# A change to a kernel

A Trainium2 kernel in raw Bass. Each change is traced through the code before it is run; then its result is given, and at the end why.

## The inputs

From the reference program:

~~~python
kernel_name = 'mk_adj_preln_d1_adj_r2_e0acf6'
_drawn_inputs = setup_inputs
def setup_inputs(seed: int=0):
    np.random.seed(seed)
    _w = jnp.asarray
    def _rec_inputs():
        import jax
        import jax.numpy as jnp
        _gk = jax.random.key(seed)
        x = -0.0002928 + 1 * jax.random.normal(jax.random.fold_in(_gk, 1), (8, 1024, 256), jnp.float32)
        _w = (1.0 + jnp.arange(1024, dtype=jnp.float32)) ** (-0.5)
        _w = _w / _w.mean()
        _pij = jnp.clip(0.0078125 * _w[:, None] * _w[None, :], 0.0, 1.0)
        _a = jax.random.uniform(jax.random.fold_in(_gk, 2), (1024, 1024)) < _pij
        _af = _a.astype(jnp.float32)
        adj = _af
        return (x, adj)
    x, adj = _rec_inputs()
    def _L0_gnn_setup():
        import jax, jax.numpy as jnp
        import numpy as np
        B, N, D, H = (4, 1024, 256, 8)
        HD = D // H
        key = jax.random.key(seed)
        ks = jax.random.split(key, 10)
        x = jax.random.normal(ks[0], (B, N, D), dtype=jnp.float32)
        adj = (jax.random.uniform(ks[1], (N, N)) < 0.1).astype(jnp.float32)
        s = 1.0 / np.sqrt(D)
        Wq = jax.random.normal(ks[2], (D, D), dtype=jnp.float32) * s
        Wk = jax.random.normal(ks[3], (D, D), dtype=jnp.float32) * s
        Wv = jax.random.normal(ks[4], (D, D), dtype=jnp.float32) * s
        Wo = jax.random.normal(ks[5], (D, D), dtype=jnp.float32) * s
        bq = jnp.zeros((D,), jnp.float32)
        bk = jnp.zeros((D,), jnp.float32)
        bv = jnp.zeros((D,), jnp.float32)
        bo = jnp.zeros((D,), jnp.float32)
        return {'x': x, 'adj': adj, 'Wq': Wq, 'bq': bq, 'Wk': Wk, 'bk': bk, 'Wv': Wv, 'bv': bv, 'Wo': Wo, 'bo': bo}
    _L0_gnn_all = _L0_gnn_setup()
    _L0_gnn_in = {k: v for k, v in _L0_gnn_all.items() if k in ('Wq', 'bq', 'Wk', 'bk', 'Wv', 'bv', 'Wo', 'bo')}
    del _L0_gnn_all
    return {'x': x, 'adj': adj, 'L0_gnn_Wq': _L0_gnn_in['Wq'], 'L0_gnn_bq': _L0_gnn_in['bq'], 'L0_gnn_Wk': _L0_gnn_in['Wk'], 'L0_gnn_bk': _L0_gnn_in['bk'], 'L0_gnn_Wv': _L0_gnn_in['Wv'], 'L0_gnn_bv': _L0_gnn_in['bv'], 'L0_gnn_Wo': _L0_gnn_in['Wo'], 'L0_gnn_bo': _L0_gnn_in['bo']}
def setup_inputs(seed=0):
    import zlib
    import numpy as np
    out = dict(_drawn_inputs(seed))
    spreads = {'L0_gnn_bq': (0.0, 0.701),
     'L0_gnn_bk': (0.0, 0.8),
     'L0_gnn_bv': (0.0, 0.1),
     'L0_gnn_bo': (0.0, 0.1)}
    factors = {}
    for name, (base, spread) in spreads.items():
        noise = np.random.default_rng([zlib.crc32(name.encode()), seed]).standard_normal(out[name].shape)
        drawn = base * np.exp(spread * noise) if base else spread * noise
        out[name] = jnp.asarray(drawn.astype(out[name].dtype))
    for name, factor in factors.items():
        out[name] = (out[name] * factor).astype(out[name].dtype)
    return out
~~~

## The kernel

This version passes the check below.

~~~python
from contextlib import ExitStack
import concourse.bass as bass
from concourse import mybir
F32 = mybir.dt.float32
F32R = mybir.dt.float32r
ALU = mybir.AluOpType
ACT = mybir.ActivationFunctionType
P = 128
BANK = 512
BATCH, TOKENS, DIM, HEADS = 8, 1024, 256, 8
HEAD_DIM = DIM // HEADS
PARTS = P // HEAD_DIM
PHASES = HEADS // PARTS
TILES = TOKENS // P
DCH = DIM // P
CHUNKS = TOKENS // BANK
UNIT_TILES = 2
UNIT_Q = UNIT_TILES * P
UNIT_ROWS = UNIT_TILES * PARTS
UNITS = TILES // UNIT_TILES
ROWS = UNITS * UNIT_ROWS
BATCH_ROWS = PHASES * ROWS
BATCH_UNITS = PHASES * UNITS
RING = 4
SCORES_AHEAD, MASK_AHEAD, EXP_AHEAD = 4, 3, 2
ACT_COPIES = ()
EPS = 1e-5
MASKED = 1e9
START_MIN = 3.0e38
QK_STEPS = 2 * CHUNKS
V_STEPS = TILES * P // BANK
HT_STEPS = DCH * CHUNKS
PREP_STEPS = HT_STEPS + QK_STEPS + V_STEPS
HEAD_DMAS = 2 * PARTS
SIDE = ({1: ("inv", 0, 0, 1), 3: ("o", 3, 0, 2), 4: ("o", 3, 1, 2), 5: ("qk", 0, 0, 2), 6: ("qk", 0, 1, 2),
         9: ("inv", 0, 0, 1), 10: ("qk", 1, 0, 2), 11: ("qk", 1, 1, 2), 12: ("qk", 2, 0, 2), 13: ("qk", 2, 1, 2),
         14: ("qk", 3, 0, 2), 15: ("qk", 3, 1, 2), 17: ("inv", 0, 0, 1), 18: ("v", 0, 0, 2), 19: ("v", 0, 1, 2),
         20: ("v", 1, 0, 2), 21: ("v", 1, 1, 2), 22: ("ht", 0, 0, 1), 23: ("ht", 1, 0, 1), 25: ("inv", 0, 0, 1),
         26: ("ht", 2, 0, 1), 27: ("ht", 3, 0, 1)},
        {1: ("inv", 0, 0, 1), 2: ("qk", 0, 0, 2), 3: ("qk", 0, 1, 2), 4: ("qk", 1, 0, 2), 5: ("qk", 1, 1, 2),
         6: ("qk", 2, 0, 2), 7: ("qk", 2, 1, 2), 9: ("inv", 0, 0, 1), 10: ("qk", 3, 0, 2), 11: ("qk", 3, 1, 2),
         12: ("o", 0, 0, 2), 13: ("o", 0, 1, 2), 14: ("v", 0, 0, 2), 15: ("v", 0, 1, 2), 17: ("inv", 0, 0, 1),
         18: ("v", 1, 0, 2), 19: ("v", 1, 1, 2), 20: ("o", 1, 0, 2), 21: ("o", 1, 1, 2), 25: ("inv", 0, 0, 1),
         28: ("o", 2, 0, 2), 29: ("o", 2, 1, 2)})
HEAD = 7
NORM_ROW = 2
STATS_SLOT = 8
def side_work(g, i, first, last):
    work = SIDE[g].get(i)
    if work is None:
        return None
    kind = work[0]
    if first and g == 0 and i < HEAD and kind in ("inv", "o"):
        return None
    if last and (kind == "ht" or g == 1 and kind in ("qk", "v")):
        return None
    return work
def gnn_kernel(nc, x, adj, Wq, bq, Wk, bk, Wv, bv, Wo, bo, out):
    SCALE = float(HEAD_DIM) ** -0.5
    x_v = x.rearrange("b (t p) d -> b p t d", p=P)
    out_v = out.rearrange("b (t p) d -> b p t d", p=P)
    adj_v = adj.rearrange("(t p) k -> p t k", p=P)
    with ExitStack() as ctx:
        def sb(name, shape, dt=F32):
            return ctx.enter_context(nc.sbuf_tensor(name, shape, dt))
        def pb(name, shape, dt=F32):
            return ctx.enter_context(nc.psum_tensor(name, shape, dt))
        def sem(name):
            return ctx.enter_context(nc.semaphore(name))
        mask = sb("mask", [P, TILES, TOKENS])
        q_stack = [sb(f"q_stack{g}", [P, PARTS, TOKENS], F32R) for g in range(PHASES)]
        k_stack = [sb(f"k_stack{g}", [P, PARTS, TOKENS], F32R) for g in range(PHASES)]
        rows = sb("rows", [P, RING, TOKENS])
        turned_p = sb("turned_p", [P, PARTS, TILES, UNIT_Q])
        hi = [sb(f"{n}_hi", [P, TOKENS], F32R) for n in "qk"]
        lo = [sb(f"{n}_lo", [P, TOKENS], F32R) for n in "qk"]
        ht = sb("ht", [P, DCH, TOKENS])
        xn = sb("xn", [P, TILES, DIM])
        v = [sb(f"v{g}", [P, TILES, P]) for g in range(PHASES)]
        w = {n: sb(f"w{n}", [P, DCH, DIM]) for n in "qkvo"}
        heads_t = [sb("heads_t0", [P, TOKENS]), sb("heads_t1", [P, 2, UNIT_Q])]
        res = sb("res", [P, 2, UNIT_TILES, DIM])
        inv_wide = sb("inv_wide", [P, UNIT_TILES, PARTS, HEAD_DIM])
        inv_t = sb("inv_t", [P, UNIT_Q])
        ident = sb("ident", [P, P])
        bv_row = sb("bv_row", [P, DIM])
        bo_row = sb("bo_row", [P, DIM])
        bias = {n: sb(f"b{n}_col", [P, PHASES]) for n in "qk"}
        row_min = sb("row_min", [P, RING])
        row_sum = sb("row_sum", [P, 2, UNIT_ROWS])
        row_inv = sb("row_inv", [P, UNIT_ROWS])
        stats = sb("stats", [P, TILES, 6])
        mean_var = sb("mean_var", [P, TILES, 2])
        ln = {n: sb(f"ln_{n}", [P, TILES]) for n in ("neg_mean", "var", "power", "rstd", "t0", "t1", "t2")}
        ps_scores = [pb(f"ps_scores{i}", [P, TOKENS]) for i in range(2)]
        ps_turn = [pb(f"ps_turn{i}", [P, PARTS, P]) for i in range(2)]
        ps_heads = pb("ps_heads", [P, BANK])
        ps_side = pb("ps_side", [P, BANK])
        START = 1
        weights_in = sem("weights_in")
        mask_in = sem("mask_in")
        x_in = sem("x_in")
        res_in = [sem(f"res_in{i}") for i in range(2)]
        stacked = [[sem(f"stacked{g}_{h}") for h in range(PARTS)] for g in range(PHASES)]
        out_stored = sem("out_stored")
        weights_ready = sem("weights_ready")
        mask_ready = sem("mask_ready")
        ident_ready = sem("ident_ready")
        stats_done = sem("stats_done")
        moments_done = sem("moments_done")
        ln_chain = sem("ln_chain")
        normed = sem("normed")
        scores_done = sem("scores_done")
        masked = sem("masked")
        exp_done = sem("exp_done")
        turn_a = sem("turn_a")
        turn_b = sem("turn_b")
        copied_a = sem("copied_a")
        copied_b = sem("copied_b")
        heads_done = sem("heads_done")
        inv_done = sem("inv_done")
        inv_spread = sem("inv_spread")
        inv_turned = sem("inv_turned")
        inv_copied = sem("inv_copied")
        heads_normed = sem("heads_normed")
        ht_turned = sem("ht_turned")
        ht_done = sem("ht_done")
        qk_done = sem("qk_done")
        hi_done = sem("hi_done")
        lo_done = sem("lo_done")
        v_done = sem("v_done")
        v_ready = sem("v_ready")
        o_done = sem("o_done")
        res_ready = sem("res_ready")
        out_ready = sem("out_ready")
        def row(b, g, i):
            return b * BATCH_ROWS + (g * ROWS + i)
        def unit(b, g, u):
            return b * BATCH_UNITS + (g * UNITS + u)
        def ahead(g, i, k):
            return g * ROWS + i + k
        def qk_step(b, g, s):
            return b * (2 * QK_STEPS) + (g * QK_STEPS + s)
        def v_step(b, g, s):
            return b * (2 * V_STEPS) + (g * V_STEPS + s)
        def held(eng, count):
            return count if isinstance(count, int) else eng.snap(eng.to_reg(count))
        def slots(eng, slot, tail):
            def rest_of(b, last):
                for g in range(PHASES):
                    for i in range(HEAD if g == 0 else 0, ROWS):
                        slot(b, g, i, False, last)
            for i in range(HEAD):
                slot(0, 0, i, True, False)
            with eng.Fori(0, BATCH - 1) as b:
                rest_of(b, False)
                for i in range(HEAD):
                    slot(b + 1, 0, i, False, False)
            rest_of(BATCH - 1, True)
            tail()
        block = ctx.enter_context(nc.Block())
        @block.sync
        def _(sp):
            def load_x(b):
                sp.dma_start(xn[:], x_v[b]).then_inc(x_in, 16)
            def load_res(b, u):
                sp.dma_start(res[:, u % 2], x_v[b, :, u * UNIT_TILES:(u + 1) * UNIT_TILES, :]
                             ).then_inc(res_in[u % 2], 16)
            def stack(bg, g, rows_before):
                if rows_before is not None:
                    sp.wait_ge(scores_done, rows_before)
                sp.wait_ge(lo_done, qk_step(bg, g, QK_STEPS - 1) + 1)
                for h in range(PARTS):
                    for dst, parts in ((q_stack[g], (hi[0], lo[0], hi[0], lo[0])),
                                       (k_stack[g], (hi[1], hi[1], lo[1], lo[1]))):
                        for r in range(PARTS):
                            sp.dma_start(dst[r * HEAD_DIM:(r + 1) * HEAD_DIM, h, :].bitcast(F32),
                                         parts[r][h * HEAD_DIM:(h + 1) * HEAD_DIM, :].bitcast(F32)
                                         ).then_inc(stacked[g][h], 16)
            load_x(0)
            for n, src in zip("qkvo", (Wq, Wk, Wv, Wo)):
                sp.dma_start(w[n][:], src.rearrange("(c p) n -> p c n", p=P)).then_inc(weights_in, 16)
            for n, src in zip("qk", (bq, bk)):
                sp.dma_start(bias[n][:], src.rearrange("(g p) -> p g", p=P), allow_slow_non_contiguous=True).then_inc(weights_in, 16)
            for row_t, src in ((bv_row, bv), (bo_row, bo)):
                sp.dma_start(row_t[:], src.partition_broadcast(P)).then_inc(weights_in, 16)
            sp.dma_start(mask[:], adj_v).then_inc(mask_in, 16)
            load_res(0, 0)
            load_res(0, 1)
            stack(0, 0, None)
            sp.wait_ge(ht_turned, HT_STEPS)
            load_x(1)
            def body(b, left):
                stack(b, 1, row(b, 0, 0) + 1)
                if left > 1:
                    sp.wait_ge(ht_turned, b * HT_STEPS + 2 * HT_STEPS)
                    load_x(b + 2)
                if left > 0:
                    stack(b + 1, 0, row(b, 1, 0))
                for u in range(UNITS):
                    sp.wait_ge(out_ready, b * UNITS + (u + 1))
                    sp.dma_start(out_v[b, :, u * UNIT_TILES:(u + 1) * UNIT_TILES, :], res[:, u % 2]
                                 ).then_inc(out_stored, 16)
                    if u + 2 < UNITS or left > 0:
                        sp.wait_ge(out_stored, (b * UNITS + (u + 1)) * 16)
                        load_res(*((b, u + 2) if u + 2 < UNITS else (b + 1, u + 2 - UNITS)))
            with sp.Fori(0, BATCH - 2) as b:
                body(b, 2)
            body(BATCH - 2, 1)
            body(BATCH - 1, 0)
            sp.wait_ge(out_stored, BATCH * UNITS * 16)
        @block.gpsimd
        def _(pool):
            pool.sem_inc(inv_spread, START)
            pool.memset(ident[:], 0.0).then_inc(turn_b, RING)
            pool.wait_ge(turn_b, RING)
            pool.affine_select(out=ident[:], in_=ident[:], compare_op=ALU.not_equal, fill=1.0, base=0,
                               pattern=[[-1, P]], channel_multiplier=1).then_inc(ident_ready, 1)
            pool.memset(ln["power"][:], -0.5).then_inc(ln_chain, 1)
            pool.wait_ge(weights_in, 8 * 16)
            LN_STEPS = 7
            def own():
                pool.wait_ge(ident_ready, 1)
            def norm(b):
                base = b * LN_STEPS + 1
                count = held(pool, b * TILES + TILES)
                own()
                pool.wait_ge(moments_done, count)
                mean, var = mean_var[:, :, 0], mean_var[:, :, 1]
                pool.tensor_scalar(ln["neg_mean"][:], mean, -1.0, None, ALU.mult).then_inc(ln_chain, 1)
                pool.tensor_scalar(ln["var"][:], var, EPS, None, ALU.add).then_inc(ln_chain, 1)
                pool.wait_ge(ln_chain, base + 2)
                pool.tensor_tensor(ln["t0"][:], ln["var"][:], ln["power"][:], ALU.pow).then_inc(ln_chain, 1)
                pool.wait_ge(ln_chain, base + 3)
                pool.tensor_tensor(ln["t1"][:], ln["t0"][:], ln["t0"][:], ALU.mult).then_inc(ln_chain, 1)
                pool.wait_ge(ln_chain, base + 4)
                pool.tensor_tensor(ln["t2"][:], ln["t1"][:], ln["var"][:], ALU.mult).then_inc(ln_chain, 1)
                count = held(pool, base + 5)
                own()
                pool.wait_ge(ln_chain, count)
                pool.tensor_scalar(ln["t1"][:], ln["t2"][:], -0.5, 1.5, ALU.mult, ALU.add).then_inc(ln_chain, 1)
                pool.wait_ge(ln_chain, base + 6)
                pool.tensor_tensor(ln["rstd"][:], ln["t0"][:], ln["t1"][:], ALU.mult).then_inc(ln_chain, 1)
                count = held(pool, base + 7)
                own()
                pool.wait_ge(ln_chain, count)
                for t in range(TILES):
                    pool.tensor_scalar(xn[:, t, :], xn[:, t, :], ln["neg_mean"][:, t:t + 1],
                                       ln["rstd"][:, t:t + 1], ALU.add, ALU.mult).then_inc(normed, 1)
            norm(0)
            def body(b, last):
                for g in range(PHASES):
                    for u in range(UNITS):
                        count = held(pool, unit(b, g, u) + 1)
                        own()
                        pool.wait_ge(inv_done, count)
                        pool.wait_ge(inv_turned, count)
                        pool.tensor_copy(inv_wide[:], row_inv[:].rearrange("p (t h) -> p t h", h=PARTS)
                                         .unsqueeze(3).to_broadcast([P, UNIT_TILES, PARTS, HEAD_DIM])
                                         ).then_inc(inv_spread, 1)
                        if g == 0 and u == 1 and not last:
                            norm(b + 1)
                        if g == 0 and u == 3 or g == 1 and u < UNITS - 1:
                            k = 0 if g == 0 else u + 1
                            pool.wait_ge(res_in[k % 2], (b * (UNITS // 2) + (k // 2 + 1)) * 16)
                            pool.tensor_tensor(res[:, k % 2], res[:, k % 2],
                                               bo_row[:].unsqueeze(1).to_broadcast([P, UNIT_TILES, DIM]),
                                               ALU.add).then_inc(res_ready, 1)
            with pool.Fori(0, BATCH - 1) as b:
                body(b, False)
            body(BATCH - 1, True)
        @block.scalar
        def _(act):
            def exp(m, n):
                act.wait_ge(masked, n + 1)
                u, j = m // UNIT_ROWS, m % UNIT_ROWS
                nc.scalar.activation(rows[:, m % RING, :], rows[:, m % RING, :], ACT.Exp,
                                     bias=row_min[:, m % RING:m % RING + 1], scale=-1.0,
                                     accum_out=row_sum[:, u % 2, j:j + 1]).then_inc(exp_done, 1)
            def copy_a(b, g, i):
                act.wait_ge(turn_a, row(b, g, i) + 1)
                t, h = i // PARTS % UNIT_TILES, i % PARTS
                nc.scalar.activation(turned_p[:, h, 0:PARTS, t * P:(t + 1) * P], ps_turn[0][:], ACT.Copy
                                     ).then_inc(copied_a, 1)
            def copy_b(b, g, i):
                act.wait_ge(turn_b, row(b, g, i) + (RING + 1))
                t, h = i // PARTS % UNIT_TILES, i % PARTS
                nc.scalar.activation(turned_p[:, h, PARTS:TILES, t * P:(t + 1) * P], ps_turn[1][:], ACT.Copy
                                     ).then_inc(copied_b, 1)
            def high_part(b, g, s):
                act.wait_ge(qk_done, qk_step(b, g, s) + 1)
                nc.scalar.activation(hi[s % 2][:, s // 2 * BANK:(s // 2 + 1) * BANK], ps_side[:], ACT.Identity,
                                     bias=bias["qk"[s % 2]][:, g:g + 1]).then_inc(hi_done, 1)
            def copy_ht(b, s):
                act.wait_ge(ht_turned, b * HT_STEPS + (s + 1))
                c, k = s // DCH, s % DCH
                nc.scalar.activation(ht[:, k, c * BANK:(c + 1) * BANK], ps_side[:], ACT.Relu).then_inc(ht_done, 1)
            def copy_inv(turned):
                act.wait_ge(inv_turned, turned + START)
                act.wait_ge(heads_normed, turned - 1 + START)
                nc.scalar.activation(inv_t[:], ps_side[:, 0:UNIT_Q], ACT.Copy).then_inc(inv_copied, 1)
            act.sem_inc(copied_a, START)
            act.wait_ge(weights_ready, 2)
            for s in range(HT_STEPS):
                copy_ht(0, s)
            for s in range(QK_STEPS):
                high_part(0, 0, s)
            for m in range(EXP_AHEAD):
                exp(m, m)
            def slot(b, g, i, first, last):
                m = ahead(g, i, EXP_AHEAD)
                if not (last and m >= BATCH_ROWS):
                    exp(m, row(b, 0, m))
                kind, s, part, parts = side_work(g, i - 1, first, last) or (None, 0, 0, 0)
                if kind == "inv":
                    copy_inv(unit(b, g, i // UNIT_ROWS))
                if kind == "ht":
                    copy_ht(b + 1, s)
                if kind == "qk" and part == parts - 1:
                    if s == 0:
                        for h in range(PARTS):
                            act.wait_ge(stacked[g][h], (b + 1) * (HEAD_DMAS * 16))
                    high_part(*((b, 1) if g == 0 else (b + 1, 0)), s)
                copy_a(b, g, i)
                if i % UNIT_ROWS in ACT_COPIES:
                    copy_b(b, g, i)
            def tail():
                copy_inv(BATCH * BATCH_UNITS)
            slots(act, slot, tail)
        @block.vector
        def _(dve):
            def mask_row(m, n, qt):
                count = held(dve, n + 1)
                dve.wait_ge(mask_ready, 1)
                dve.wait_ge(scores_done, count)
                dve.wait_ge(turn_b, count)
                nc.vector.tensor_tensor_reduce(out=rows[:, m % RING, :], in0=ps_scores[m % 2][:],
                                               in1=mask[:, qt, :], scale=1.0, scalar=START_MIN,
                                               op0=ALU.add, op1=ALU.min,
                                               accum_out=row_min[:, m % RING:m % RING + 1]).then_inc(masked, 1)
            def tile_of(m):
                return m % ROWS // PARTS
            def copy_b(b, g, i):
                dve.wait_ge(turn_b, row(b, g, i) + (RING + 1))
                t, h = i // PARTS % UNIT_TILES, i % PARTS
                nc.vector.tensor_copy(turned_p[:, h, PARTS:TILES, t * P:(t + 1) * P], ps_turn[1][:]
                                      ).then_inc(copied_b, 1)
            def low_part(b, g, s):
                dve.wait_ge(hi_done, qk_step(b, g, s) + 1)
                cols = slice(s // 2 * BANK, (s // 2 + 1) * BANK)
                nc.vector.scalar_tensor_tensor(out=lo[s % 2][:, cols], in0=ps_side[:],
                                               scalar=bias["qk"[s % 2]][:, g:g + 1],
                                               in1=hi[s % 2][:, cols].bitcast(F32),
                                               op0=ALU.add, op1=ALU.subtract).then_inc(lo_done, 1)
            def copy_v(b, g, s):
                dve.wait_ge(v_done, v_step(b, g, s) + 1)
                nc.vector.tensor_tensor(v[g][:, s * PARTS:(s + 1) * PARTS, :],
                                        ps_side[:].rearrange("p (t n) -> p t n", n=P),
                                        bv_row[:, g * P:(g + 1) * P].unsqueeze(1).to_broadcast([P, PARTS, P]),
                                        ALU.add).then_inc(v_ready, 1)
            def moments(b, t):
                if t == 0:
                    dve.wait_ge(x_in, (b + 1) * 16)
                nc.vector.bn_stats(stats[:, t, :], xn[:, t, :]).then_inc(stats_done, 1)
                count = held(dve, b * TILES + (t + 1))
                dve.wait_ge(x_in, 16)
                dve.wait_ge(stats_done, count)
                nc.vector.bn_aggr(mean_var[:, t, :], stats[:, t, :]).then_inc(moments_done, 1)
            def invert(before, u):
                dve.wait_ge(exp_done, before * UNIT_ROWS)
                dve.wait_ge(inv_spread, before - 1 + START)
                nc.vector.reciprocal(row_inv[:], row_sum[:, u % 2, :]).then_inc(inv_done, 1)
            def norm_heads(before, g, u):
                dve.wait_ge(inv_copied, before)
                dve.wait_ge(heads_done, before)
                dst = heads_t[0][:, u * UNIT_Q:(u + 1) * UNIT_Q] if g == 0 else heads_t[1][:, u % 2, :]
                nc.vector.tensor_tensor(dst, ps_heads[:, 0:UNIT_Q], inv_t[:], ALU.mult
                                        ).then_inc(heads_normed, 1)
            def finish(count, u):
                dve.wait_ge(o_done, count)
                dve.wait_ge(res_ready, count)
                nc.vector.tensor_tensor(res[:, u % 2], ps_side[:].rearrange("p (t d) -> p t d", d=DIM),
                                        res[:, u % 2], ALU.add).then_inc(out_ready, 1)
            dve.sem_inc(copied_b, START)
            dve.sem_inc(heads_normed, START)
            for t in range(TILES):
                moments(0, t)
            dve.wait_ge(weights_in, 8 * 16)
            nc.vector.tensor_scalar(w["q"][:], w["q"][:], -SCALE, None, ALU.mult).then_inc(weights_ready, 1)
            nc.vector.tensor_scalar(bias["q"][:], bias["q"][:], -SCALE, None, ALU.mult).then_inc(weights_ready, 1)
            dve.wait_ge(weights_ready, 2)
            for s in range(QK_STEPS):
                low_part(0, 0, s)
            dve.wait_ge(mask_in, 16)
            nc.vector.tensor_scalar(mask[:], mask[:], 1.0, -MASKED, ALU.subtract, ALU.mult).then_inc(mask_ready, 1)
            dve.wait_ge(mask_ready, 1)
            for s in range(V_STEPS):
                copy_v(0, 0, s)
            for m in range(MASK_AHEAD):
                mask_row(m, m, 0)
            def slot(b, g, i, first, last):
                m = ahead(g, i, MASK_AHEAD)
                if not (last and m >= BATCH_ROWS):
                    mask_row(m, row(b, 0, m), tile_of(m))
                kind, s, part, parts = side_work(g, i - 1, first, last) or (None, 0, 0, 0)
                if kind in ("qk", "v") and part == parts - 1:
                    {"qk": low_part, "v": copy_v}[kind](*((b, 1) if g == 0 else (b + 1, 0)), s)
                if kind == "o" and part == parts - 1:
                    finish(b * UNITS + (0 if g == 0 else s + 1), s)
                if g == 0 and STATS_SLOT <= i < STATS_SLOT + TILES and not last:
                    moments(b + 1, i - STATS_SLOT)
                u = i // UNIT_ROWS
                if not (first and i < HEAD):
                    pg, pu = (g, u - 1) if u else (1 - g, UNITS - 1)
                    if i % UNIT_ROWS == 0:
                        invert(unit(b, g, u), pu)
                    if i % UNIT_ROWS == NORM_ROW:
                        norm_heads(unit(b, g, u), pg, pu)
                if i % UNIT_ROWS not in ACT_COPIES:
                    copy_b(b, g, i)
            def tail():
                units = BATCH * BATCH_UNITS
                invert(units, UNITS - 1)
                norm_heads(units, 1, UNITS - 1)
                finish(BATCH * UNITS, UNITS - 1)
            slots(dve, slot, tail)
        @block.tensor
        def _(pe):
            def side_wait(b, g, i, first, last):
                pg, pi = g, i - 1
                while pi >= 0 or pg == 1:
                    if pi < 0:
                        pg, pi = 0, ROWS - 1
                    if side_work(pg, pi, first, last) is not None:
                        break
                    pi -= 1
                if pi < 0:
                    if first:
                        pe.wait_ge(v_ready, V_STEPS)
                    else:
                        pe.wait_ge(out_ready, b * UNITS - 1)
                    return
                kind, s, _, _ = side_work(pg, pi, first, last)
                nb, ng = (b, 1) if pg == 0 else (b + 1, 0)
                if kind == "qk":
                    pe.wait_ge(lo_done, qk_step(nb, ng, s) + 1)
                elif kind == "v":
                    pe.wait_ge(v_ready, v_step(nb, ng, s) + 1)
                elif kind == "ht":
                    pe.wait_ge(ht_done, (b + 1) * HT_STEPS + (s + 1))
                elif kind == "inv":
                    pe.wait_ge(inv_copied, unit(b, pg, pi // UNIT_ROWS))
                else:
                    pe.wait_ge(out_ready, b * UNITS + (0 if pg == 0 else s + 1))
            def scores(m, n, wait_free, fills):
                g, i = m // ROWS % PHASES, m % ROWS
                qt, h = i // PARTS, i % PARTS
                if fills is not None:
                    pe.wait_ge(stacked[g][h], fills * (HEAD_DMAS * 16))
                if wait_free:
                    pe.wait_ge(masked, n - 1)
                for c in range(CHUNKS):
                    mm = nc.tensor.matmul(ps_scores[m % 2][:, c * BANK:(c + 1) * BANK],
                                          q_stack[g][:, h, qt * P:(qt + 1) * P],
                                          k_stack[g][:, h, c * BANK:(c + 1) * BANK], start=True, stop=True)
                mm.then_inc(scores_done, 1)
            def turn(b, g, i, half):
                n = row(b, g, i)
                bank, done, copied = ((ps_turn[0], turn_a, copied_a), (ps_turn[1], turn_b, copied_b))[half]
                if half == 0:
                    pe.wait_ge(exp_done, n + 1)
                pe.wait_ge(copied, n + START)
                for k in range(PARTS):
                    kt = half * PARTS + k
                    tr = nc.tensor.transpose(bank[:, k, :], rows[:, i % RING, kt * P:(kt + 1) * P], ident[:])
                tr.then_inc(done, 1)
            def qk(b, g, s, k):
                n = "qk"[s % 2]
                mm = nc.tensor.matmul(ps_side[:], w[n][:, k, g * P:(g + 1) * P],
                                      ht[:, k, s // 2 * BANK:(s // 2 + 1) * BANK],
                                      start=(k == 0), stop=(k == DCH - 1))
                if k == DCH - 1:
                    mm.then_inc(qk_done, 1)
            def values(g, s, half):
                for t in range(half * 2, half * 2 + 2):
                    tok = slice((s * PARTS + t) * P, (s * PARTS + t + 1) * P)
                    for k in range(DCH):
                        mm = nc.tensor.matmul(ps_side[:, t * P:(t + 1) * P], ht[:, k, tok],
                                              w["v"][:, k, g * P:(g + 1) * P], start=(k == 0), stop=(k == DCH - 1))
                if half == 1:
                    mm.then_inc(v_done, 1)
            def turn_ht(s):
                c, k = s // DCH, s % DCH
                for t in range(PARTS):
                    tr = nc.tensor.transpose(ps_side[:, t * P:(t + 1) * P],
                                             xn[:, c * PARTS + t, k * P:(k + 1) * P], ident[:])
                tr.then_inc(ht_turned, 1)
            def project_out(before, u, half):
                if half == 0:
                    pe.wait_ge(heads_normed, before + START)
                t = half
                q0 = u * UNIT_Q + t * P
                lhs = (heads_t[0][:, q0:q0 + P], heads_t[1][:, u % 2, t * P:(t + 1) * P])
                for g in range(PHASES):
                    mm = nc.tensor.matmul(ps_side[:, t * DIM:(t + 1) * DIM], lhs[g], w["o"][:, g, :],
                                          start=(g == 0), stop=(g == PHASES - 1))
                if half == 1:
                    mm.then_inc(o_done, 1)
            def turn_inv(before):
                pe.wait_ge(inv_spread, before + START)
                for t in range(UNIT_TILES):
                    tr = nc.tensor.transpose(ps_side[:, t * P:(t + 1) * P],
                                             inv_wide[:, t].rearrange("p h d -> p (h d)"), ident[:])
                tr.then_inc(inv_turned, 1)
            def heads(n, before, g, half):
                pe.wait_ge((copied_a, copied_b)[half], n + START)
                if half == 0:
                    pe.wait_ge(heads_normed, before - 1 + START)
                for kt in range(half * PARTS, (half + 1) * PARTS):
                    for h in range(PARTS):
                        mm = nc.tensor.matmul(ps_heads[h * HEAD_DIM:(h + 1) * HEAD_DIM, 0:UNIT_Q],
                                              v[g][:, kt, h * HEAD_DIM:(h + 1) * HEAD_DIM],
                                              turned_p[:, h, kt, :], start=(kt == 0), stop=(kt == TILES - 1))
                if half == 1:
                    mm.then_inc(heads_done, 1)
            pe.sem_inc(inv_turned, START)
            pe.wait_ge(ident_ready, 1)
            pe.wait_ge(normed, TILES)
            for s in range(HT_STEPS):
                if s:
                    pe.wait_ge(ht_done, s)
                turn_ht(s)
            pe.wait_ge(weights_ready, 2)
            pe.wait_ge(ht_done, HT_STEPS)
            for s in range(QK_STEPS):
                if s:
                    pe.wait_ge(lo_done, s)
                for k in range(DCH):
                    qk(0, 0, s, k)
            pe.wait_ge(lo_done, QK_STEPS)
            for s in range(V_STEPS):
                if s:
                    pe.wait_ge(v_ready, s)
                values(0, s, 0)
                values(0, s, 1)
            for m in range(SCORES_AHEAD):
                scores(m, m, m >= 2, 1)
            def slot(b, g, i, first, last):
                n, u = row(b, g, i), i // UNIT_ROWS
                for half in range(2):
                    if i % UNIT_ROWS == 0 and not (first and i == 0):
                        heads(n, unit(b, g, u), g if u else 1 - g, half)
                    turn(b, g, i, half)
                m = ahead(g, i, SCORES_AHEAD)
                if not (last and m >= BATCH_ROWS):
                    if m % ROWS < PARTS:
                        fills = b + (1 if m < BATCH_ROWS else 2)
                    else:
                        fills = None
                    scores(m, row(b, 0, m), True, fills)
                work = side_work(g, i, first, last)
                if work is None:
                    return
                kind, s, part, parts = work
                if part == 0:
                    side_wait(b, g, i, first, last)
                if kind == "inv":
                    turn_inv(unit(b, g, u))
                elif kind == "qk":
                    qk(b, 1 - g, s, part)
                elif kind == "v":
                    values(1 - g, s, part)
                elif kind == "ht":
                    if s == 0:
                        pe.wait_ge(normed, (b + 2) * TILES)
                    turn_ht(s)
                else:
                    project_out(unit(b, g, 0) if g == 0 else unit(b, 1, s) + 1, s, part)
            def tail():
                b, units = BATCH - 1, BATCH * BATCH_UNITS
                for half in range(2):
                    heads(BATCH * BATCH_ROWS, units, 1, half)
                pe.wait_ge(out_ready, BATCH * UNITS - 1)
                turn_inv(units)
                pe.wait_ge(inv_copied, units)
                for half in range(2):
                    project_out(units, UNITS - 1, half)
            slots(pe, slot, tail)
_INS = ["x", "adj", "L0_gnn_Wq", "L0_gnn_bq", "L0_gnn_Wk", "L0_gnn_bk", "L0_gnn_Wv", "L0_gnn_bv",
        "L0_gnn_Wo", "L0_gnn_bo"]
def kernel(**inputs):
    import numpy as _np
    import concourse.bacc as _bacc
    from concourse.bass_utils import run_bass_kernel_spmd as _run
    nc = _bacc.Bacc("TRN2", target_bir_lowering=False, num_devices=1)
    arrays, args = {}, []
    for name in _INS:
        a = _np.ascontiguousarray(inputs[name])
        arrays[f"in_{name}"] = a
        args.append(nc.dram_tensor(f"in_{name}", a.shape, mybir.dt.from_np(a.dtype), kind="ExternalInput").ap())
    args.append(nc.dram_tensor("out_0", (BATCH, TOKENS, DIM), F32, kind="ExternalOutput").ap())
    gnn_kernel(nc, *args)
    r = _run(nc, [arrays], core_ids=[0])
    return r.results[0]["out_0"]
~~~

## The check

Each version is built for the chip and then run in the instruction-level simulator with its race detector on. The run must end, and the outputs must be finite and agree with the reference within bounds. A version can fail by a data race, a semaphore race, a deadlock, NaN or inf, wrong values, a read of memory that it has not written, or a refusal by the build. The simulator fills memory that was never written with NaN and refuses most reads of bytes that still belong to an earlier tile.

## Change 1, to the kernel above

~~~diff
--- before.py
+++ after.py
@@ -22,7 +22,7 @@
 BATCH_ROWS = PHASES * ROWS
 BATCH_UNITS = PHASES * UNITS
 RING = 4
-SCORES_AHEAD, MASK_AHEAD, EXP_AHEAD = 4, 3, 2
+SCORES_AHEAD, MASK_AHEAD, EXP_AHEAD = 4, 3, 1
 ACT_COPIES = ()
 EPS = 1e-5
 MASKED = 1e9
@@ -32,25 +32,22 @@
 HT_STEPS = DCH * CHUNKS
 PREP_STEPS = HT_STEPS + QK_STEPS + V_STEPS
 HEAD_DMAS = 2 * PARTS
-SIDE = ({1: ("inv", 0, 0, 1), 3: ("o", 3, 0, 2), 4: ("o", 3, 1, 2), 5: ("qk", 0, 0, 2), 6: ("qk", 0, 1, 2),
-         9: ("inv", 0, 0, 1), 10: ("qk", 1, 0, 2), 11: ("qk", 1, 1, 2), 12: ("qk", 2, 0, 2), 13: ("qk", 2, 1, 2),
-         14: ("qk", 3, 0, 2), 15: ("qk", 3, 1, 2), 17: ("inv", 0, 0, 1), 18: ("v", 0, 0, 2), 19: ("v", 0, 1, 2),
-         20: ("v", 1, 0, 2), 21: ("v", 1, 1, 2), 22: ("ht", 0, 0, 1), 23: ("ht", 1, 0, 1), 25: ("inv", 0, 0, 1),
-         26: ("ht", 2, 0, 1), 27: ("ht", 3, 0, 1)},
-        {1: ("inv", 0, 0, 1), 2: ("qk", 0, 0, 2), 3: ("qk", 0, 1, 2), 4: ("qk", 1, 0, 2), 5: ("qk", 1, 1, 2),
-         6: ("qk", 2, 0, 2), 7: ("qk", 2, 1, 2), 9: ("inv", 0, 0, 1), 10: ("qk", 3, 0, 2), 11: ("qk", 3, 1, 2),
-         12: ("o", 0, 0, 2), 13: ("o", 0, 1, 2), 14: ("v", 0, 0, 2), 15: ("v", 0, 1, 2), 17: ("inv", 0, 0, 1),
-         18: ("v", 1, 0, 2), 19: ("v", 1, 1, 2), 20: ("o", 1, 0, 2), 21: ("o", 1, 1, 2), 25: ("inv", 0, 0, 1),
-         28: ("o", 2, 0, 2), 29: ("o", 2, 1, 2)})
+SIDE_STEPS = ((("qk", 0, (1, 2)), ("o", 3, (4, 5)), ("qk", 1, (6, 7)), ("qk", 2, (10, 11)), ("qk", 3, (13, 14)),
+               ("v", 0, (18, 19)), ("v", 1, (21, 22)), ("ht", 0, (25,)), ("ht", 1, (26,)), ("ht", 2, (28,)),
+               ("ht", 3, (30,))),
+              (("qk", 0, (1, 2)), ("qk", 1, (4, 5)), ("qk", 2, (7, 9)), ("qk", 3, (11, 12)), ("o", 0, (13, 14)),
+               ("v", 0, (15, 17)), ("o", 1, (20, 21)), ("v", 1, (23, 25)), ("o", 2, (28, 29))))
+SIDE = [{i: (kind, s, part, len(at)) for kind, s, at in steps for part, i in enumerate(at)} for steps in SIDE_STEPS]
 HEAD = 7
-NORM_ROW = 2
-STATS_SLOT = 8
+INV_ROW, NORM_ROW = 1, 2
+STATS_SLOTS = (8, 9, 12, 15, 16, 17, 19, 20)
+NORM_UNIT = 2
 def side_work(g, i, first, last):
     work = SIDE[g].get(i)
     if work is None:
         return None
     kind = work[0]
-    if first and g == 0 and i < HEAD and kind in ("inv", "o"):
+    if first and g == 0 and i < HEAD and kind == "o":
         return None
     if last and (kind == "ht" or g == 1 and kind in ("qk", "v")):
         return None
@@ -258,7 +255,7 @@
                         pool.tensor_copy(inv_wide[:], row_inv[:].rearrange("p (t h) -> p t h", h=PARTS)
                                          .unsqueeze(3).to_broadcast([P, UNIT_TILES, PARTS, HEAD_DIM])
                                          ).then_inc(inv_spread, 1)
-                        if g == 0 and u == 1 and not last:
+                        if g == 0 and u == NORM_UNIT and not last:
                             norm(b + 1)
                         if g == 0 and u == 3 or g == 1 and u < UNITS - 1:
                             k = 0 if g == 0 else u + 1
@@ -298,7 +295,7 @@
             def copy_inv(turned):
                 act.wait_ge(inv_turned, turned + START)
                 act.wait_ge(heads_normed, turned - 1 + START)
-                nc.scalar.activation(inv_t[:], ps_side[:, 0:UNIT_Q], ACT.Copy).then_inc(inv_copied, 1)
+                nc.scalar.activation(inv_t[:], ps_heads[:, UNIT_Q:], ACT.Copy).then_inc(inv_copied, 1)
             act.sem_inc(copied_a, START)
             act.wait_ge(weights_ready, 2)
             for s in range(HT_STEPS):
@@ -312,7 +309,7 @@
                 if not (last and m >= BATCH_ROWS):
                     exp(m, row(b, 0, m))
                 kind, s, part, parts = side_work(g, i - 1, first, last) or (None, 0, 0, 0)
-                if kind == "inv":
+                if i % UNIT_ROWS == INV_ROW + 1 and not (first and i < HEAD):
                     copy_inv(unit(b, g, i // UNIT_ROWS))
                 if kind == "ht":
                     copy_ht(b + 1, s)
@@ -407,8 +404,8 @@
                     {"qk": low_part, "v": copy_v}[kind](*((b, 1) if g == 0 else (b + 1, 0)), s)
                 if kind == "o" and part == parts - 1:
                     finish(b * UNITS + (0 if g == 0 else s + 1), s)
-                if g == 0 and STATS_SLOT <= i < STATS_SLOT + TILES and not last:
-                    moments(b + 1, i - STATS_SLOT)
+                if g == 0 and i in STATS_SLOTS and not last:
+                    moments(b + 1, STATS_SLOTS.index(i))
                 u = i // UNIT_ROWS
                 if not (first and i < HEAD):
                     pg, pu = (g, u - 1) if u else (1 - g, UNITS - 1)
@@ -448,8 +445,6 @@
                     pe.wait_ge(v_ready, v_step(nb, ng, s) + 1)
                 elif kind == "ht":
                     pe.wait_ge(ht_done, (b + 1) * HT_STEPS + (s + 1))
-                elif kind == "inv":
-                    pe.wait_ge(inv_copied, unit(b, pg, pi // UNIT_ROWS))
                 else:
                     pe.wait_ge(out_ready, b * UNITS + (0 if pg == 0 else s + 1))
             def scores(m, n, wait_free, fills):
@@ -509,7 +504,7 @@
             def turn_inv(before):
                 pe.wait_ge(inv_spread, before + START)
                 for t in range(UNIT_TILES):
-                    tr = nc.tensor.transpose(ps_side[:, t * P:(t + 1) * P],
+                    tr = nc.tensor.transpose(ps_heads[:, UNIT_Q + t * P:UNIT_Q + (t + 1) * P],
                                              inv_wide[:, t].rearrange("p h d -> p (h d)"), ident[:])
                 tr.then_inc(inv_turned, 1)
             def heads(n, before, g, half):
@@ -558,15 +553,15 @@
                     else:
                         fills = None
                     scores(m, row(b, 0, m), True, fills)
+                if i % UNIT_ROWS == INV_ROW and not (first and i < HEAD):
+                    turn_inv(unit(b, g, u))
                 work = side_work(g, i, first, last)
                 if work is None:
                     return
                 kind, s, part, parts = work
                 if part == 0:
                     side_wait(b, g, i, first, last)
-                if kind == "inv":
-                    turn_inv(unit(b, g, u))
-                elif kind == "qk":
+                if kind == "qk":
                     qk(b, 1 - g, s, part)
                 elif kind == "v":
                     values(1 - g, s, part)
@@ -580,9 +575,8 @@
                 b, units = BATCH - 1, BATCH * BATCH_UNITS
                 for half in range(2):
                     heads(BATCH * BATCH_ROWS, units, 1, half)
+                turn_inv(units)
                 pe.wait_ge(out_ready, BATCH * UNITS - 1)
-                turn_inv(units)
-                pe.wait_ge(inv_copied, units)
                 for half in range(2):
                     project_out(units, UNITS - 1, half)
             slots(pe, slot, tail)
~~~

### Trace

1. Hunks in order.
- `EXP_AHEAD` 2→1: touches `rows`, `row_sum`, `exp_done`.
- `SIDE` is rebuilt from `SIDE_STEPS`: no "inv" entries, other work moved; `ps_side`.
- `INV_ROW`, `STATS_SLOTS`, `NORM_UNIT`: new constants.
- `side_work`: "inv" drops out of the filter.
- Pool: `norm(b + 1)` moves from unit 1 to unit 2.
- ACT `copy_inv`: reads `ps_heads[:, UNIT_Q:]`, called by row number.
- DVE: `moments` at listed slots.
- PE: the `inv_copied` wait leaves `side_wait`; `turn_inv` writes `ps_heads` columns 256..511, called by row number; the tail moves `turn_inv` and drops a wait.

2. EXP_AHEAD. The prologue gives `exp(0, 0)`; slot i gives exp of row i+1, so rows are consecutive and each occurs once. PE `turn` at slot i waits `exp_done, n + 1`, met by ACT slot i-1. ACT slot i waits `masked` for row i+1, which DVE issues at slot i-2 (`MASK_AHEAD` 3; rows 0..2 in the prologue). DVE's `mask_row` of row i+3 waits `turn_b` for row i-1, a PE slot behind. `invert` at slot 8 waits `exp_done` 8, which is row 7, ACT slot 6. No cycle. The last call, m=64 in the last batch, is skipped.

3. Could exp overwrite `row_sum` too soon? Row 16 reuses half 0 at ACT slot 15. ACT `copy_inv(1)` at slot 10 has already waited for `inv_turned`, hence `inv_spread`, hence `inv_done` of invert(1). It now comes later than before, so the margin grows.

4. The new keys. g=0: qk0 1,2; o3 4,5; qk1 6,7; qk2 10,11; qk3 13,14; v0 18,19; v1 21,22; ht 25,26,28,30. g=1: qk0 1,2; qk1 4,5; qk2 7,9; qk3 11,12; o0 13,14; v0 15,17; o1 20,21; v1 23,25; o2 28,29. No index repeats and no two groups interleave. The gaps at 8, 16 and 24 contain only heads, turns and scores, none in `ps_side`; `turn_inv` at 9, 17, 25 writes `ps_heads`. So a `first_mm` inside another `ps_side` accumulation cannot occur.

5. `side_wait` by hand. First batch, i=1: the walk ends below 0 with `first`, so it waits `v_ready` 2, the prologue's last user of the bank. Later batches, i=1: `out_ready, b * UNITS - 1`; the previous batch's last side work is o2, with `finish((b-1)*4+3)`, equal. At i=4, o3 finds qk0 and waits its `lo_done`. At i=6 in the first head, "o" is filtered and the walk reaches qk0; otherwise `out_ready` b*4 matches `finish(b*UNITS+0, 3)` at DVE slot 6. g=1 i=1 finds ht 3 at 30 and waits `ht_done`, which covers all of `ht` for qk. Last batch, g=1 o0: earlier qk and ht are filtered, so it reaches v1 of g=0. Each wait names the true last reader.

6. Does removing "inv" drop another guard? In the last batch the old inv at 25 waited for `v_ready` of v1 before heads read `v[1]`. Now heads at g=1 slot 8 waits `heads_normed, before - 1 + START`. That count needs `norm_heads` of DVE slot 2 of g=1, issued long after `copy_v` at DVE slot 23 of g=0. The Trainium skill says VectorE is strict FIFO, and engine-attached updates fire on completion; its warning of stale reads concerns adjacent instructions with nothing between, whereas many DVE instructions lie between here. In other batches ht 0 at 25 waits `v_ready` directly, and v1 of g=1 is covered by o2 at 28. Held by DVE order in the last batch.

7. `turn_inv` into the heads bank. Heads of a unit runs both halves inside slot i%8==0, with `stop` at kt 7; `turn_inv` follows at i%8==1 after scores. No heads accumulation is open when the transposes clear the bank's bits. The Trainium skill's PSUM page says clearing touches bits, not data, so columns 0..255 remain readable. The next heads begins with `start=(kt == 0)` in each quadrant.

8. Collision on that bank. PE writes heads and inv, ACT reads the right half, DVE the left. ACT waits `inv_turned, turned + START`: at turned=1 that is 2, meaning START plus turn 1, so PE writes are finished. DVE `norm_heads` waits `inv_copied, before`, so ACT's read is complete. PE's next heads waits `heads_normed, before - 1 + START`: for before=2 this is 2, START plus norm 1. PE → ACT → DVE → PE is a full chain; `turn_inv` is behind the same heads wait in PE order. The operand is [128, 256] fp32, matching `inv_t`; 512 columns fit one bank.

9. Call conditions. PE: i=1 first skipped, then i=9 with unit 1; ACT i=10 with 1; DVE i=10 with 1. Middle: g=1 i=1, unit(b,1,0). Tail: `turn_inv(64)`, `copy_inv(64)`, `norm_heads(64)`, then `project_out` waits `heads_normed` 65, which depends on 64's copy. The dropped tail `inv_copied` wait guarded `ps_side`, no longer written by inv; `out_ready` 31 still precedes the projection. At ACT slot 26 `copy_inv` precedes `copy_ht`, PE's order too; at g=1 slot 10 `copy_inv` precedes `high_part`, and DVE's `low_part` precedes `norm_heads`; consistent.

10. Norm at unit 2: is there a cycle with PE's `normed` wait at slot 25? Pool u=2 needs `inv_done` from DVE slot 24 (exp row 23, ACT slot 22) and `inv_turned` from PE slot 17. Moments end at DVE slot 20 in index order 0..7, so `stats_done` counts agree. `turn_inv` at slot 25 needs only u=2's spread, made before norm. Norm then needs nothing from PE. u=3's spread is wanted at g=1 slot 1, later. No cycle.

11. SP and the rest. `stack(b,1)` needs qk3 at 13,14; scores want it at PE slot 28. `load_x(b+2)` waits ht 3 at slot 30, before `stack(b+1,0)`, wanted at g=1 slot 28. ACT `high_part` s=0 now runs at slot 3 and waits `stacked`, which PE already needed at slots 28..31 before. `hi`/`lo` stay guarded. `project_out` for o1 at 20 needs the norm of slot 18, o2 at 28 that of 26, o3 at 4 that of slot 2. Pool's res adds: k=2 follows finish o0 at DVE slot 15 and k=3 follows o1 at 22; finish of o2 (slot 30) needs k=2, and of o3 needs k=3; no loop. ht copies start after v1's matmuls, by PE order and `ht_turned`.

12. Weighing. No fault survives. The riskiest new access is `turn_inv` and its ACT read sharing the heads bank; it is closed by `dve.wait_ge(inv_copied, before)` together with `pe.wait_ge(heads_normed, before - 1 + START)`. The residual doubt is `v[1]` in the last batch, resting on DVE order rather than a direct wait. The forecast is a pass.

Verdict before the run: it passes the check (chance of passing: 88 in 100).

### Result

The version passed the check.

## Why change 1 passed

A near version deadlocked:

~~~text
DeadlockException: Deadlock detected!
simulate(): machine quiescent with 11 timeline(s) still parked — deadlock:
  Core 0: PE waits for ACT, ACT waits for PE.
  The program has branches, so an instruction said to be still to come may never run.
  Core 0: PE is stuck at I-3651 (Matmult, kernel.py:474): ht_done (Sem135) is 7 and must be >= 8. ACT I-827 (Activation, kernel.py:294) adds 1 on each pass of its loop, and ACT is stuck in that loop at I-890; 2 more instructions would add to it.
[cut]
~~~

From that version to this one:

~~~diff
--- before.py
+++ after.py
@@ -34,6 +34,6 @@
 HEAD_DMAS = 2 * PARTS
 SIDE_STEPS = ((("qk", 0, (1, 2)), ("o", 3, (4, 5)), ("qk", 1, (6, 7)), ("qk", 2, (10, 11)), ("qk", 3, (13, 14)),
-               ("v", 0, (18, 19)), ("v", 1, (21, 22)), ("ht", 0, (25,)), ("ht", 1, (27,)), ("ht", 2, (29,)),
-               ("ht", 3, (31,))),
+               ("v", 0, (18, 19)), ("v", 1, (21, 22)), ("ht", 0, (25,)), ("ht", 1, (26,)), ("ht", 2, (28,)),
+               ("ht", 3, (30,))),
               (("qk", 0, (1, 2)), ("qk", 1, (4, 5)), ("qk", 2, (7, 9)), ("qk", 3, (11, 12)), ("o", 0, (13, 14)),
                ("v", 0, (15, 17)), ("o", 1, (20, 21)), ("v", 1, (23, 25)), ("o", 2, (28, 29))))
~~~

It holds because every piece of side work sits at row 30 or lower. PE does a row's work in slot i, while ACT and DVE look it up one slot later with `side_work(g, i - 1, first, last)`. Slots run from 0 to 31 in each phase, and at i = 0 the key is -1, which `SIDE` does not hold. Work at row 31 therefore has no consumer. Here `("ht", 3, (30,))` is picked up by ACT in slot 31 through `copy_ht(b + 1, s)`.

The near version put it at `(31,)`. PE turned that block, but no ACT instruction copied it. `ht_done` received 4 increments in the prologue and 3 in the loop pass, which gives the 7 of the message. PE's next side work, `qk` at row 1 of phase 1, finds ht 3 in `side_wait` and waits for `(b + 1) * HT_STEPS + (s + 1)`, which is 8 for b = 0. The message's one increment at I-827 plus "2 more instructions" fits three copies in the loop. ACT is likely stuck on a later PE result such as `turn_a`; the message does not name that wait. The rule comes from the code and is confirmed by the message.

The trace in hindsight. The forecast was right. Step 5 came nearest to the deciding place: it recounted that row 1 of phase 1 "finds ht 3 at 30 and waits `ht_done`", but did not ask which ACT slot makes that increment or whether row 31 would have one. Step 4 checked repeats and interleaving of the keys, not their upper end. Step 12 instead ranked the shared heads bank as riskiest; that chain recounts correctly. The pass settles, for the simulator, the doubt about `v[1]` in the last batch; on the chip it was not run.

To carry over. When a schedule table of a software-pipelined loop is re-timed and consumers look up the producer's row one slot late, check that the last row of each phase holds no work, since its consumer would fall outside the phase, and count the increments against the next wait.
